# A change to a kernel

A Trainium2 kernel in raw Bass. Each change is traced through the code before it is run; then its result is given, and at the end why.

## The inputs

From the reference program:

~~~python
kernel_name = 'mk_flamingo_gated_d1_seqx_r4_f0c29f'
~~~

The reference program's inputs, by name, type and shape:

~~~text
x: float32 [64, 128, 512]
ctx_2048: float32 [64, 128, 512]
g_xattn: float32 [1]
g_ffn: float32 [1]
L0_xattn_Wh: float32 [4, 128, 128]
L0_xattn_wg_w: float32 [512, 512]
L0_xattn_wo_w: float32 [512, 512]
L0_xattn_gn_gamma: float32 [512]
L0_xattn_gn_beta: float32 [512]
L0_ffn_gate_w: float32 [1408, 512]
L0_ffn_up_w: float32 [1408, 512]
L0_ffn_down_w: float32 [512, 1408]
L0_ffn_gate_s: float32 [1408]
L0_ffn_up_s: float32 [1408]
L0_ffn_down_s: float32 [512]
~~~

## The kernel

This version passes the check below. Parts that the changes do not touch are left out, as marked.

~~~python
import numpy as np
import concourse.bass as bass
from concourse import mybir
from contextlib import ExitStack
B, S, D, H, HD, NI = 64, 128, 512, 4, 128, 11
INTER = NI * 128
NG = B // 4
LATE = B - 6
NS = 6
NP = (NG - NS) // 2
UP = 256.0
SEMAPHORES = (
# ... lines 13 to 15 left out
    + ["wys", "wyl", "x2s", "x2l"]
    + ["sres", "wld0", "wld1"]
    + ["ones", "eps", "rs", "rs2", "cthi", "ctlo", "sadd", "p15"]
    + ["wq0", "wq1", "wq2", "sst", "gst"]
    + ["p1", "p2", "p3", "p4", "p5", "p6", "p7", "p1c", "p5c", "sa", "sb", "oph", "hsh"]
    + ["sand", "opt", "opl", "oplp", "hsl", "u2", "c12", "c21", "c22", "ha", "hb"]
    + ["G", "tbx", "tbw", "tb2", "z", "v", "w", "lows", "o", "wo", "gm", "um", "dn"]
    + ["tbxh", "tbwh", "tb2h", "scaledhi", "whhi", "cthf", "zhi", "vev", "wev", "vhi", "wohi", "tg", "si", "hhi"]
    + ["st", "mv", "xn", "tbxe", "tbwe", "tb2e", "scaledlo", "whlo", "ctlf", "zlo", "acc", "and", "xlo", "lowm"]
    + ["ad", "ahi", "alo", "flag", "vlo", "wolo", "nm", "nr", "aff", "wm", "wylo", "wyb", "x2b", "x1", "st2", "mv2", "nm2", "xn2", "ds", "h", "hlo"]
    + ["mass", "bound", "lim"]
    + ["oe", "of", "gs", "top", "topd", "all", "inv", "dpk", "dmv"])
class Program:
    def __init__(self, engine, s):
        self.engine, self.s, self.seen = engine, s, {}
    def wait_ge(self, name, value):
        if self.seen.get(name, 0) < value:
            self.seen[name] = value
            self.engine.wait_ge(self.s[name], value)
RSTDS = 4 + B // 2 - 2
def xm(u, i):
    return 4 * u - 4 + i + 1
def xsplit(u, i):
# ... lines 39 to 47 stand in the diff
        return SECOND.get(event, -1)
    if q == 3:
        return 3 + HALVES[event] + (3 if HALVES[event] >= 6 else 0)
    return 5 * (q - 4) + 11 + HALVES[event]
def pairs_at(event, half):
    return [q for q in range(2, B // 2) if half_of(q, event) == half]
def residues(of, j=0):
    return {"gate": 8, "down": 14, "sums": 15 + j}[of]
PARTS = [(0, 0, 5), (1, 0, 5), (0, 5, 9), (1, 5, 9), (0, 9, NI), (1, 9, NI)] + [(i, *part) for i in range(2, 8) for part in ((0, 5), (5, NI))]
def parts_with(m, i, unit):
    n = [k for k, (tile, first, end) in enumerate(PARTS) if tile == i and first <= unit < end][0]
    return len(PARTS) * m + n + 1
def slot_free(p, n):
    g, j = divmod(n, 15)
    if j < 11:
        p.wait_ge("h", 11 * g + j + 1)
    else:
        p.wait_ge("oe", 4 * g + j - 11 + 1)
def gated_layer(nc, x, x_t, ctx_t, wh, wh_t, wg, wo, gate_t, up_t, down_t, cols, rows, decay, eye, out):
    f32, f32r, u32, i32 = mybir.dt.float32, mybir.dt.float32r, mybir.dt.uint32, mybir.dt.int32
    f16, bf16, u16 = mybir.dt.float16, mybir.dt.bfloat16, mybir.dt.uint16
    ALU = mybir.AluOpType
    ACT = mybir.ActivationFunctionType
    AX = mybir.AxisListType
    stack = ExitStack()
    with stack:
# ... lines 74 to 96 left out
        for i in range(2):
            placed(f"wyt{i}", [128, 4, 256])
        wyt = [over(f"wy_part{i}", f"wyt{i}", 0, [128, 4, 256], f16) for i in range(2)]
# ... lines 100 to 127 left out
        xr = placed("xr", [128, 8, 512])
# ... lines 129 to 195 left out
        wo_v = wo.rearrange("(k p) n -> p k n", p=128)
        chunks = [(src[128 * k:128 * k + 128, :], dst[:, k, :])
                  for first in range(2) for src, dst in ((gate_t, gate), (up_t, up)) for k in (first, first + 2)]
# ... lines 199 to 237 left out
        def wyt_of(t):
            if t in (1, 3):
                return wyt_first
            return [w[:, :, 128 * (t % 2):128 * (t % 2) + 128] for w in wyt]
        def wt_of(q):
            return xbuf[:, :, :].rearrange("p t (k n) -> p (t k) n", n=256) if q == 1 else raw[:, 2:4, :].rearrange("p t (k n) -> p (t k) n", n=256)
# ... lines 244 to 247 left out
        def turned_y(q):
            return turned[0] if q % 2 == 0 else turned_odd[0]
# ... lines 250 to 256 left out
        def _(e):
# ... lines 258 to 280 left out
                e.dma_start(dst, src).then_inc(s[f"wld{c % 2}"], 16)
            def w_store(t):
                p.wait_ge("wev", t + 1)
                e.dma_start(w_s[t // 4, :, t % 4, :], tmp[:, t % 2, :]).then_inc(s[f"wst{t % 2}"], 16)
            def low_load(c, half):
                n = 2 * c + half
                p.wait_ge("and", n)
                at = 1408 * (c - 8) + 704 * half
                e.dma_start(stg[:, :], down_flat[:, at:at + 704]).then_inc(s["lowld"], 16)
            def v_load(q):
                if q:
                    p.wait_ge("vlo", q)
                else:
                    p.wait_ge("ctlo", ctl(NG - 1, 1))
                p.wait_ge("vst0", 16 * (q + 1))
                p.wait_ge("vst1", 16 * (q + 1))
                e.dma_start(raw[:, 0:2, :], v_s[:, 2 * q:2 * q + 2, :]).then_inc(s["vld"], 16)
            def w_load(q):
                if q == 0:
                    p.wait_ge("ctlo", ctl(NG - 1, 3))
                elif q == 1:
                    p.wait_ge("sst", 64)
                    p.wait_ge("sand", 16)
# ... lines 304 to 310 stand in the diff
            def down_load(i):
                if i == 0:
                    p.wait_ge("w", B)
                    p.wait_ge("v", B)
                    p.wait_ge("ad", 1)
                rows = slice(384 * i, min(384 * i + 384, INTER))
                e.dma_start(down[:, 3 * i:min(3 * i + 3, NI), :], down_t[rows, :].rearrange("(i p) n -> p i n", p=128)).then_inc(s["dld"], 16)
# ... lines 318 to 323 stand in the diff
                        p.wait_ge("ad", 1)
                e.dma_start(xr[:, 2 * (q % 2):2 * (q % 2) + 2, :], x_v[:, 2 * q:2 * q + 2, :]).then_inc(s[f"xa{q % 2}"], 16)
            def x1_store(q):
                p.wait_ge("x1", 2 * q + 2)
                e.dma_start(x1_s[:, 2 * q:2 * q + 2, :], xr[:, 2 * (q % 2):2 * (q % 2) + 2, :]).then_inc(s[f"x1s{q % 2}"], 16)
            def residual(q):
                p.wait_ge(f"x1s{q % 2}", 16 * (q // 2 + 1))
                if q >= 2:
                    p.wait_ge(f"out{q % 2}", 16 * (q // 2))
                else:
                    p.wait_ge("alo", 1)
                e.dma_start(xr[:, 4 + 2 * (q % 2):6 + 2 * (q % 2), :], x1_s[:, 2 * q:2 * q + 2, :]).then_inc(s[f"res{q % 2}"], 16)
            def out_store(q):
                p.wait_ge("of", 2 * q + 2)
                e.dma_start(out_v[:, 2 * q:2 * q + 2, :], xr[:, 4 + 2 * (q % 2):6 + 2 * (q % 2), :]).then_inc(s[f"out{q % 2}"], 16)
            def y_out(q):
                p.wait_ge("wyb", 2 * q - 2)
                if q > 3:
                    p.wait_ge("wyl", 64 * (q - 3))
                e.dma_start(wy_s[q % 2].rearrange("t p n -> p t n"), tbuf).then_inc(s["wys"], 16)
            def x2_out(q):
                p.wait_ge("x2b", 2 * q - 2)
                e.dma_start(x2_s[q].rearrange("t p n -> p t n"), xbuf[:, :, :]).then_inc(s["x2s"], 16)
# ... lines 347 to 352 left out
            def weights_copy(o, k):
                src, first = {G1: (gate, 0), G2: (gate, 2), U2: (up, 2)}[o]
                p.wait_ge("sres", residues("gate"))
                e.dma_start(ws_s[:, :, k, o, :].rearrange("j p n -> p j n"),
                            src[:, first + k, :].rearrange("p (j n) -> p j n", n=128)).then_inc(s["gst"], 16)
            def weights_in(n):
# ... lines 359 to 362 left out
                    p.wait_ge("o", B // 2)
                if n == 1:
                    p.wait_ge("wylo", B // 2 - 2)
                    p.wait_ge("vlo", B // 2)
                if n == 2:
                    p.wait_ge("x1s0", 16 * (B // 4))
                    p.wait_ge("x1s1", 16 * (B // 4))
                if n >= 3:
                    p.wait_ge("p4", n - 2)
                    p.wait_ge("sres", residues("sums", n - 3))
                e.dma_start(wbuf[n % 3][:, :, :, :], ws_s[n % NI]).then_inc(s[f"wq{n % 3}"], 16)
            def pair_in(q):
                p.wait_ge("x2s", 16 * (q - 1))
                if q < 2 * NS + 4:
                    p.wait_ge("wo", B)
                else:
                    p.wait_ge("opl", 5 * ((q - 2 * NS) // 4))
                to = fb if q % 4 < 2 else fa
                blocks_in(x2_s[q], to[:, q % 2, :, :], "x2l")
            def blocks_in(scratch, dst, name):
                src = scratch.rearrange("t (u r) (c a j) -> a r c (t u) j", u=4, c=4, a=4)
                for a in range(4):
                    to = dst[32 * a:32 * a + 32, :, :].rearrange("r c (x j) -> r c x j", j=32)
# ... lines 386 to 392 stand in the diff
                if q > 3:
                    p.wait_ge("tb2e", q + 1)
                blocks_in(x2_s[q], turned_x2(q), "x2l")
            e.dma_start(xr[:, 0, :], x_v[:, 0, :]).then_inc(s["xt0"], 16)
            e.dma_start(xr[:, 1, :], x_v[:, 1, :]).then_inc(s["xl0"], 16)
            e.dma_start(ident[:, :], eye).then_inc(s["xt2"], 16)
            e.dma_start(xr[:, 2, :], x_v[:, 2, :]).then_inc(s["xt1"], 16)
            e.dma_start(xr[:, 3, :], x_v[:, 3, :]).then_inc(s["xl1"], 16)
            e.dma_start(wh_first[0], wh_t.rearrange("h e d -> e h d")).then_inc(s["whr"], 16)
            for k in range(4):
                e.dma_start(tmp[:, k, :], wg[128 * k:128 * k + 128, :]).then_inc(s[f"wgr{k}"], 16)
            ct_load(0, 1)
            e.dma_start(wh_first[1], wh.rearrange("h d e -> d h e")).then_inc(s["whr2"], 16)
            ct_load(0, 0)
            x_load(2)
            xt_load(2)
            x_load(3)
            xt_load(3)
            ct_load(1, 0)
            ct_load(1, 1)
            p.wait_ge("wev", 2)
            x_load(4)
            xt_load(4)
# ... lines 416 to 423 left out
            for g in range(1, NG):
# ... lines 425 to 435 left out
                if not more:
                    p.wait_ge("xlo", xsplit(B // 2 - 1, 1))
                    w_load(0)
                    v_load(1)
                    w_load(1)
                    x_again(0)
# ... lines 442 to 453 left out
                else:
                    v_load(0)
# ... lines 456 to 466 left out
            x_again(1)
            v_load(2)
            w_store(LATE + 1)
            w_store(LATE + 2)
            v_load(3)
            w_store(LATE + 3)
            w_store(LATE + 4)
            w_store(LATE + 5)
            v_load(4)
            for i in range(4):
                down_load(i)
            for g in range(NS):
                for step in range(15):
                    n = 15 * g + step
                    if step == 0 and g:
                        out_store(2 * g - 1)
                    if step == 4:
                        residual(2 * g)
                        residual(2 * g + 1)
                    if n >= 14 and n <= 74 and (n - 14) % 12 == 0:
                        c = (n - 14) // 12
                        weights_copy((G1, G2, U2)[c // 2], c % 2)
                    for half in (2 * n, 2 * n + 1):
                        for q in pairs_at("x2_out", half):
                            x2_out(q)
                        for q in pairs_at("x1_out", half):
                            x1_store(q)
                        for q in pairs_at("y_out", half):
                            y_out(q)
# ... lines 496 to 513 stand in the diff
                            for q in range(4):
                                pair_in(2 * NS + q)
                        if step in (8, 9, 10):
                            weights_in(step - 8)
                    if step == 13:
                        out_store(2 * g)
            out_store(2 * NS - 1)
            for m in range(NP):
                q = 2 * NS + 4 * m
                for j in range(NI):
                    n = NI * m + j
                    if j == 2 and m:
                        out_store(q - 1)
                    if j == 6:
                        residual(q)
                        residual(q + 1)
                    if n and j and n + 2 < NI * NP:
                        weights_in(n + 2)
                    if j == NI - 1 and m + 1 < NP:
                        weights_in(n + 3)
                    if j in (2, 4, 6, 8) and m + 1 < NP:
                        pair_in(q + 3 + j // 2)
                out_store(q)
# ... lines 537 to 548 left out
        def _(e):
            p = Program(e, s)
            def xt_hi(t):
                p.wait_ge("tbx", t + 1)
                e.copy(xt_to(t, 0), bank_x(t)).then_inc(s["tbxh"])
            def x_hi(u, half):
# ... lines 555 to 557 left out
                e.copy(unit_to(u, 0, half), unit(u, half)).then_inc(s["tbxh"])
            def ct_hi(g, h):
# ... lines 560 to 562 left out
                e.copy(ct[g % 2][0][:, h, :], raw[:, h, :]).then_inc(s["cthf"])
            def z_hi(n):
                p.wait_ge("z", n + 1)
                e.copy(zt[:, 0, n % 4, :], pz[n % 2]).then_inc(s["zhi"])
            def ct_first(h):
                p.wait_ge(f"ct{h // 2}", 16)
                e.copy(ct[0][0][:, h, :], raw[:, h, :]).then_inc(s["cthf"])
# ... lines 570 to 579 left out
            def v_out(t):
# ... lines 581 to 585 left out
                e.copy(tmp[:, 2 + t % 2, :].rearrange("p (h n) -> p h n", h=4), ps[t % 2][:, :, 0, :]).then_inc(s["vev"])
# ... lines 587 to 599 left out
            def v_hi(q):
# ... lines 601 to 607 left out
                e.copy(vs_of(q)[0], raw[:, 0:2, :]).then_inc(s["vhi"])
# ... lines 609 to 624 left out
            def affine(dst, src):
# ... lines 626 to 628 left out
            def y_affine(t):
                p.wait_ge("inv", 5)
                p.wait_ge("tbw", t + 1)
                if t >= 2:
                    p.wait_ge("wm", t - 1)
                affine(tile_of(turned[0], t), bank_y(t))
            def y_pair_affine(q):
                p.wait_ge("wyl", 64 * (q - 1))
                affine(turned_y(q), turned_y(q))
            def wy_hi(t):
                p.wait_ge("wm", t + 1)
                if t == 1:
                    p.wait_ge("v", B)
                elif t:
                    p.wait_ge("wo", t - 1)
                e.copy(wyt_of(t)[0][:, :, :], tile_of(wt_of(t // 2), t)).then_inc(s["tbwh"])
            def norm2_pair(q):
                for t in (2 * q, 2 * q + 1):
                    p.wait_ge("nm2", q - 1)
                    if t >= 6:
                        p.wait_ge("x2b", t - 5)
                    else:
                        p.wait_ge("tb2", t - 1)
                    e.activation(xn[:, t % 2, :], xr[:, t % 4, :], ACT.Identity, bias=nm2[:, t % 8:t % 8 + 1],
                                 scale=rs2[:, t % 8:t % 8 + 1]).then_inc(s["xn2"])
            def x2_hi(t):
                p.wait_ge("tb2", t + 1)
                e.copy(x2_to(t, 0), bank_y(t)).then_inc(s["tb2h"])
# ... lines 657 to 663 stand in the diff
                e.copy(x2_pair(q, 0), turned_x2(q)[:, :, :]).then_inc(s["tb2h"])
            def hidden_hi(m):
                p.wait_ge("h", m + 1)
                if m == 0:
                    p.wait_ge("w", B)
                e.copy(hid[0][m % 11], tmp[:, m % 3, :]).then_inc(s["hhi"])
            def operand_hi(m, k):
                o = (A1, B2, A2, T1, T2, T3, T4)[k]
                if k == 0 and m == 0:
                    p.wait_ge("um", NI * NS)
                elif k == 0:
                    p.wait_ge("p4", NI * m)
                if k == 0:
                    p.wait_ge("x2l", 64 * (2 * NS + 4 * m + 2))
                if k >= 3:
                    p.wait_ge("opt", 4 * m + {T1: 1, T3: 2, T2: 3, T4: 4}[o])
                e.copy(split(o, 0), before_split(o)).then_inc(s["oph"])
            def p1_copy(n):
                p.wait_ge("p1", n + 1)
                if n >= 2:
                    p.wait_ge("c21", n - 1)
                e.copy(p1b[n % 2][:, :], bank_p1[n % 2]).then_inc(s["p1c"])
            def p5_copy(n):
# ... lines 687 to 689 left out
                e.copy(p5b[n % 2][:, :], bank_p5[n % 2]).then_inc(s["p5c"])
# ... lines 691 to 702 left out
            def split_hi(m, part):
# ... lines 704 to 708 left out
                else:
                    p.wait_ge("wo", B)
                    p.wait_ge("wylo", B // 2 - 2)
                    p.wait_ge("tb2e", 2 + 2 * NS)
                    p.wait_ge("x2s", 16 * (B // 2 - 2))
                e.copy(hsp[t % 2][0][:, i0:i1, :], hall[:, i0:i1, 128 * i:128 * i + 128]).then_inc(s["hsh"])
            def down_pack(i):
                if i == 0:
                    p.wait_ge("dld", 64)
                    p.wait_ge("o", 4)
                    p.wait_ge("wo", 4)
                e.copy(down_first[:, 3 * i:min(3 * i + 3, NI), :], down[:, 3 * i:min(3 * i + 3, NI), :].bitcast(bf16)[:, :, 1::2]).then_inc(s["dpk"])
# ... lines 721 to 751 left out
            e.copy(whs[:, 0, :, :], wh_first[1]).then_inc(s["whhi"])
# ... lines 753 to 776 left out
            for g in range(1, NG):
# ... lines 778 to 790 left out
                else:
                    v_hi(0)
# ... lines 793 to 836 left out
            v_hi(1)
# ... lines 838 to 843 left out
            v_hi(2)
# ... lines 845 to 850 left out
            v_hi(3)
# ... lines 852 to 857 left out
            def attention(half):
                for q in pairs_at("hi", half):
                    wy_pair_hi(q)
                for q in pairs_at("v_hi", half):
                    if q + 1 < B // 2:
                        v_hi(q + 1)
                for q in pairs_at("normal", half):
                    y_normal(2 * q)
                    y_normal(2 * q + 1)
                for q in pairs_at("affine", half):
                    y_pair_affine(q)
                for q in pairs_at("norm2", half):
# ... lines 870 to 908 left out
        def _(e):
            p = Program(e, s)
            def stats(t):
# ... lines 912 to 920 left out
            def norm(t):
# ... lines 922 to 925 left out
                e.tensor_scalar(xn[:, t % 2, :], xr[:, t % 4, :], mv[:, t % 8, 0:1], rs[:, t % 8:t % 8 + 1],
                                ALU.subtract, ALU.mult).then_inc(s["xn"])
            def xt_lo(t):
                p.wait_ge("tbxh", t + 1)
                e.tensor_tensor(xt_to(t, 1), bank_x(t), xt_to(t, 0), ALU.subtract).then_inc(s["tbxe"])
            def normal(u, steps=(0, 1)):
                p.wait_ge("tbx", u + 3)
                p.wait_ge(f"xt{(u - 2) % 3}", 16 * ((u - 2) // 3 + 2))
                for i in steps:
                    op, value = ((ALU.subtract, ptb[:, 0:2, :]), (ALU.mult, ptb[:, 2:4, :]))[i]
# ... lines 936 to 940 left out
            def z_lo(n):
                p.wait_ge("zhi", n + 1)
                e.tensor_tensor(zt[:, 1, n % 4, :], pz[n % 2], f(zt[:, 0, n % 4, :]), ALU.subtract).then_inc(s["zlo"])
# ... lines 944 to 959 left out
            def wg_lo(k):
                p.wait_ge("scaledhi", k + 2)
                e.scalar_tensor_tensor(wgs[1][:, k, :], tmp[:, k, :], lim[:, 5:6], wgs[0][:, k, :], ALU.mult, ALU.subtract).then_inc(s["scaledlo"])
# ... lines 963 to 969 left out
            def scale_tops():
                p.wait_ge("cols", 16)
                scales = colsb[:, 0:2 * NI].rearrange("p (c i) -> p c i", c=2)
                affine = colsb[:, 2 * NI + 2:2 * NI + 10].rearrange("p (c k) -> p c k", c=2)
                e.scalar_tensor_tensor(mags[:, :, :], scales, -1.0, scales, ALU.mult, ALU.max).then_inc(s["all"])
# ... lines 975 to 977 left out
                e.scalar_tensor_tensor(gb[:, :, :], affine, -1.0, affine, ALU.mult, ALU.max).then_inc(s["all"])
# ... lines 979 to 981 left out
                e.scalar_tensor_tensor(gb[:, 0, :], gb[:, 0, :], D ** 0.5, gb[:, 1, :], ALU.mult, ALU.add).then_inc(s["all"])
                p.wait_ge("all", 22)
                e.tensor_tensor(gb[:, 0, :], gb[:, 0, :], wo_lim[:, 0, :], ALU.mult).then_inc(s["all"])
# ... lines 985 to 989 left out
            def scale_powers():
# ... lines 991 to 993 left out
                e.scalar_tensor_tensor(inv[:, 0:2], inv[:, 4:6], 4.0, inv[:, 6:8], ALU.mult, ALU.mult).then_inc(s["all"])
                e.tensor_scalar(inv[:, 10:11], inv[:, 8:9], inv[:, 9:10], lim[:, 4:5], ALU.mult, ALU.mult).then_inc(s["all"])
                p.wait_ge("all", 27)
                e.tensor_tensor(inv[:, 2:3], inv[:, 0:1], inv[:, 1:2], ALU.mult).then_inc(s["all"])
# ... lines 998 to 1001 left out
                e.tensor_scalar(inv[:, 11:12], inv[:, 10:11], D * 2.0 ** -14, None, ALU.mult).then_inc(s["all"])
# ... lines 1003 to 1007 left out
                affine = colsb[:, 2 * NI + 2:2 * NI + 10].rearrange("p (c k) -> p c k", c=2)
                factors = wo_lim[:, 0:1, :].broadcast_to((128, 2, 4))
                e.scalar_tensor_tensor(gb[:, :, :], affine, inv[:, 13:14], factors, ALU.mult, ALU.mult).then_inc(s["inv"])
# ... lines 1011 to 1029 left out
            def v_lo(q):
                p.wait_ge("vhi", q + 1)
                e.tensor_tensor(vs_of(q)[1], raw[:, 0:2, :], f(vs_of(q)[0]), ALU.subtract).then_inc(s["vlo"])
# ... lines 1033 to 1038 left out
            def wo_lo(k):
                p.wait_ge("wohi", 2 * k + 2)
                e.scalar_tensor_tensor(wos[1][k], wo_from(k), wo_lim[:, 1, k:k + 1], wos[0][k], ALU.mult, ALU.subtract).then_inc(s["wolo"])
            def wg_top(k):
                e.tensor_reduce(wg_max[:, k:k + 1], wgs[0][:, k, :], AX.X, ALU.max, apply_absolute_value=True).then_inc(s["lim"])
            def y_stats(t):
                p.wait_ge("o", t // 2 + 1)
                e.bn_stats(st[:, t % 4, :], po[:, :, t % 2, :]).then_inc(s["st"])
                p.wait_ge("st", B + t + 1)
                e.bn_aggr(mv[:, t % 8, :], st[:, t % 4, :]).then_inc(s["mv"])
            def y_normal(t):
                p.wait_ge("rs", RSTDS + t + 1)
                p.wait_ge("mv", B + t + 1)
                if t >= 2:
                    p.wait_ge("tbw", t - 1)
                e.tensor_scalar(nbuf[:, t % 2, :].rearrange("p (a n) -> p a n", a=2), po[:, :, t % 2, :],
                                mv[:, t % 8, 0:1], rs[:, t % 8:t % 8 + 1], ALU.subtract, ALU.mult).then_inc(s["nr"])
            yb_read = [("vst1", 16 * (B // 2))]
            def y_blocks(t):
                p.wait_ge("nr", t + 1)
                if t >= 6:
                    p.wait_ge("wys", 16 * (t // 2 - 2))
                else:
                    p.wait_ge("alo", 1)
                e.transpose(tbuf[:, t % 2, :], nbuf[:, t % 2, :]).then_inc(s["wyb"])
            def wy_mul(t):
                p.wait_ge("aff", t + 1)
                p.wait_ge(f"wl{t // 2 % 2}", 16)
                wt = tile_of(wt_of(t // 2), t)
                e.tensor_tensor(wt, wt, tile_of(turned[0], t), ALU.mult).then_inc(s["wm"])
# ... lines 1069 to 1075 stand in the diff
                                ALU.subtract).then_inc(s["tbwe"])
            def x1(t):
                p.wait_ge("wo", t + 1)
                p.wait_ge(f"xa{t // 2 % 2}", 16 * (t // 4 + 1))
                p.wait_ge("inv", 6)
                e.scalar_tensor_tensor(xr[:, t % 4, :], py(t), tgx[:, 0:1], xr[:, t % 4, :], ALU.mult, ALU.add).then_inc(s["x1"])
            def stats2(t):
                p.wait_ge("x1", t + 1)
                e.bn_stats(st2[:, t % 4, :], xr[:, t % 4, :]).then_inc(s["st2"])
                p.wait_ge("st2", t + 1)
                e.bn_aggr(mv2[:, t % 8, :], st2[:, t % 4, :]).then_inc(s["mv2"])
            def norm2(t):
                p.wait_ge("rs2", t + 1)
                p.wait_ge("mv2", t + 1)
                p.wait_ge("x1", t + 1)
                if t >= 2:
                    p.wait_ge("tb2", t - 1)
                e.tensor_scalar(xn[:, t % 2, :], xr[:, t % 4, :], mv2[:, t % 8, 0:1], rs2[:, t % 8:t % 8 + 1],
                                ALU.subtract, ALU.mult).then_inc(s["xn2"])
            def x2_lo(t):
                p.wait_ge("tb2h", t + 1)
                e.tensor_tensor(x2_to(t, 1), bank_y(t), x2_to(t, 0), ALU.subtract).then_inc(s["tb2e"])
            def x2_blocks(t):
                p.wait_ge("xn2", t + 1)
# ... lines 1100 to 1102 left out
            def x2_pair_lo(q):
                p.wait_ge("tb2h", q + 3)
                e.tensor_tensor(x2_pair(q, 1), turned_x2(q)[:, :, :], x2_pair(q, 0), ALU.subtract).then_inc(s["tb2e"])
            def combine(m, k):
                a1, a2, b1, b2 = fa[:, :, 0:2, :], fa[:, :, 2:4, :], fb[:, :, 0:2, :], fb[:, :, 2:4, :]
                dst, x, y = ((a1, b1, a1), (b1, b2, b1), (b2, b2, a1), (a2, a2, b2))[k]
                p.wait_ge("opl", 5 * m + 1)
                if k >= 2:
                    p.wait_ge("oplp", 2 * m + k - 1)
                p.wait_ge("opt", 4 * m + k)
                p.wait_ge("x2l", 64 * (2 * NS + 4 * m + 2))
                e.tensor_tensor(dst, x, y, ALU.subtract).then_inc(s["opt"])
            def operand_lo(m, k):
                o = (A1, B2, A2, T1, T2, T3, T4)[k]
                p.wait_ge("oph", 7 * m + k + 1)
                e.tensor_tensor(split(o, 1), before_split(o), split(o, 0), ALU.subtract).then_inc(s["oplp" if k in (1, 2) else "opl"])
            def prepare_beside(m, i):
                if i == 0:
                    operand_lo(m, 0)
                if i == 1:
                    combine(m, 0)
                if i == 2:
                    operand_lo(m, 1)
                if i == 3:
                    operand_lo(m, 3)
                    combine(m, 1)
                if i == 4:
                    combine(m, 2)
                if i == 5:
                    operand_lo(m, 2)
                    operand_lo(m, 4)
                if i == 6:
                    operand_lo(m, 5)
            def prepare(m, stage):
                if stage == 0:
                    operand_lo(m, 0)
# ... lines 1139 to 1146 stand in the diff
                    combine(m, 3)
                if stage == 3:
                    operand_lo(m, 6)
            def u2(n):
                p.wait_ge("p6", n + 1)
                p.wait_ge("p1c", n + 1)
                if n:
                    p.wait_ge("c12", n)
                else:
                    p.wait_ge("um", NI * NS)
                e.tensor_tensor(u2b[:, :], bank_p6[n % 2], p1b[n % 2][:, :], ALU.add).then_inc(s["u2"])
            def c12(n):
                p.wait_ge("p3", n + 1)
                p.wait_ge("u2", n + 1)
                if n:
                    p.wait_ge("sb", n)
                e.tensor_tensor(c12b[:, :], bank_p5[n % 2], u2b[:, :], ALU.add).then_inc(s["c12"])
            def c22(n):
                p.wait_ge("p7", n + 1)
                p.wait_ge("p15", n + 1)
                if n:
                    p.wait_ge("hb", n)
                e.tensor_tensor(c22b, bank_p6[n % 2], p5b[n % 2][:, :], ALU.add).then_inc(s["c22"])
# ... lines 1170 to 1179 left out
            def hidden_of(n, src, gates, half, name):
                j = n % NI
                p.wait_ge("dmv", 6)
                e.scalar_tensor_tensor(hall[:, j, 512 * half:512 * half + 512], src, colsb[:, NI + j:NI + j + 1], gates,
                                       ALU.mult, ALU.mult).then_inc(s[name])
# ... lines 1185 to 1195 left out
            def hidden(g, j):
# ... lines 1197 to 1200 left out
                e.scalar_tensor_tensor(tmp[:, m % 3, :], banks[2 * (n % 2) + 1], colsb[:, NI + j:NI + j + 1], tmp[:, m % 3, :],
                                       ALU.mult, ALU.mult).then_inc(s["h"])
            def finish(t):
# ... lines 1204 to 1206 left out
                e.tensor_tensor(yb, down_bank(t), ds[:, :], ALU.mult).then_inc(s["oe"])
# ... lines 1208 to 1210 left out
                e.tensor_tensor(xr[:, 4 + t % 4, :], xr[:, 4 + t % 4, :], yb, ALU.add).then_inc(s["of"])
            stats(0)
            stats(1)
            norm(0)
            stats(2)
            norm(1)
            stats(3)
# ... lines 1218 to 1227 left out
            e.scalar_tensor_tensor(gs_[1][:, :, :].rearrange("p h n -> p (h n)"), banks[0], lim[:, 1:2],
                                   gs_[0][:, :, :].rearrange("p h n -> p (h n)"), ALU.mult, ALU.subtract).then_inc(s["scaledlo"])
# ... lines 1230 to 1235 left out
            stats(4)
            stats(5)
            p.wait_ge("whhi", 1)
            e.tensor_tensor(whs[:, 1, :, :], wh_first[1], f(whs[:, 0, :, :]),
                            ALU.subtract).then_inc(s["whlo"])
            stats(6)
            z_lo(2)
            stats(7)
            z_lo(3)
            normal(2)
            v_acc(0)
            normal(3)
            v_acc(1)
            stats(8)
            stats(9)
            v_acc(2)
            v_acc(3)
            for g in range(1, NG):
# ... lines 1254 to 1256 left out
                if more:
                    normal(2 * g + 2, (0,))
                z_lo(4 * g + 2)
                z_lo(4 * g + 3)
                if more:
                    normal(2 * g + 2, (1,))
                if g == 14:
                    low_weights(11, 1)
                if g == 1:
                    stats(10)
                    stats(11)
                if more and g - 1 in (7, 8, 9, 10, 12, 13, 14):
                    low_sums(*((0, 1), (0, 3), (1, 1), (1, 3), (2, 1), (2, 3), (3, 2))[(7, 8, 9, 10, 12, 13, 14).index(g - 1)])
                if n + 4 < B:
                    stats(n + 4)
# ... lines 1272 to 1275 left out
                if not more:
                    v_lo(0)
# ... lines 1278 to 1281 left out
                normal(2 * g + 3)
                if n + 5 < B:
                    stats(n + 5)
# ... lines 1285 to 1295 left out
                if n + 6 < B:
                    stats(n + 6)
# ... lines 1298 to 1302 left out
                if n + 7 < B:
                    stats(n + 7)
# ... lines 1305 to 1313 left out
            e.scalar_tensor_tensor(xr[:, 7, :].rearrange("p (h n) -> p h n", h=4), acc, lim[:, 0:1],
                                   xr[:, 3, :].rearrange("p (h n) -> p h n", h=4), ALU.mult, ALU.mult).then_inc(s["ad"])
            p.wait_ge("ad", 1)
            e.scalar_tensor_tensor(xr[:, 7, :], xr[:, 7, :], -1.0, xr[:, 7, :], ALU.mult, ALU.max).then_inc(s["ad"])
# ... lines 1318 to 1320 left out
            e.scalar_tensor_tensor(a_sb[1][:, :], xr[:, 7, :], 1.0, f(a_sb[0][:, :]), ALU.max,
                                   ALU.subtract).then_inc(s["alo"])
# ... lines 1323 to 1327 left out
            y_stats(0)
            y_stats(1)
            y_normal(0)
            v_lo(1)
            y_normal(1)
            wy_mul(0)
            y_stats(2)
            wy_lo(0)
            y_stats(3)
            y_normal(2)
            wy_mul(1)
            y_normal(3)
            wy_lo(1)
            p.wait_ge("tg", 1)
            e.tensor_tensor(tgx[:, :], tg[:, 0:1], inv[:, 12:13], ALU.mult).then_inc(s["inv"])
            x1(0)
            wy_mul(2)
            stats2(0)
            wy_lo(2)
            v_lo(2)
            wy_mul(3)
            norm2(0)
            x1(1)
            wy_lo(3)
            stats2(1)
            x1(2)
            stats2(2)
            norm2(1)
            x2_lo(0)
            x1(3)
            stats2(3)
# ... lines 1359 to 1367 stand in the diff
            p.wait_ge("tg", 1)
            p.wait_ge("inv", 1)
            e.tensor_scalar(ds[:, :], ds[:, :], tg[:, 1:2], inv[:, 3:4], ALU.mult, ALU.mult).then_inc(s["ds"])
            e.tensor_scalar(colsb[:, 0:NI], colsb[:, 0:NI], 1.0 / UP, None, ALU.mult).then_inc(s["gs"])
            p.wait_ge("inv", 2)
            e.tensor_scalar(colsb[:, NI:2 * NI], colsb[:, NI:2 * NI], inv[:, 2:3], 1.0 / UP, ALU.mult, ALU.mult).then_inc(s["gs"])
            for g in range(NS):
                for step in range(15):
                    if 1 <= step <= 11:
                        hidden(g, step - 1)
                    if step == 0 and g:
                        finish(4 * g - 1)
                    if step >= 12:
                        finish(4 * g + step - 12)
                    if g + 1 < NS and step == 11:
# ... lines 1383 to 1394 stand in the diff
                        for q in pairs_at("mul", half):
                            wy_pair_mul(q)
                        for q in pairs_at("v_lo", half):
                            if q + 1 < B // 2:
                                v_lo(q + 1)
                        for q in pairs_at("blocks", half):
                            y_blocks(2 * q)
                            y_blocks(2 * q + 1)
                        for q in pairs_at("stats", half):
                            y_stats(2 * q)
                            y_stats(2 * q + 1)
                        for q in pairs_at("x1", half):
                            for t in (2 * q, 2 * q + 1):
                                x1(t)
                                stats2(t)
            for m in range(NP):
                t = 4 * NS + 8 * m
                finish(t - 1)
                if m:
                    combine(m, 3)
                for j in range(NI):
                    n = NI * m + j
                    if j:
# ... lines 1418 to 1434 left out
        def _(e):
            p = Program(e, s)
            powers = [0]
            def power(dst, var, eps, name, scale=None):
                if scale is None:
                    e.tensor_scalar(dst, var, eps, None, ALU.add).then_inc(s["eps"])
                else:
                    e.tensor_scalar(dst, var, eps, scale, ALU.add, ALU.mult).then_inc(s["eps"])
# ... lines 1443 to 1445 left out
            def minus_mean(dst, mean, std, name):
                e.tensor_tensor(dst, mean, std, ALU.mult).then_inc(s["eps"])
                powers[0] += 1
                p.wait_ge("eps", powers[0])
                e.tensor_scalar(dst, dst, -1.0, None, ALU.mult).then_inc(s[name])
            def rstd(t):
# ... lines 1452 to 1459 left out
            def x_lo(u, half):
                p.wait_ge("tbxh", 4 + xsplit(u, half))
                e.tensor_tensor(unit_to(u, 1, half), unit(u, half), unit_to(u, 0, half), ALU.subtract).then_inc(s["xlo"])
            def ct_lo(g, h):
# ... lines 1464 to 1466 left out
                e.tensor_tensor(ct[g % 2][1][:, h, :], raw[:, h, :], f(ct[g % 2][0][:, h, :]), ALU.subtract).then_inc(s["ctlo"])
# ... lines 1468 to 1472 left out
                p.wait_ge("mv", B + 2 * q + 2)
                power(rs[:, i:i + 2], mv[:, i:i + 2, 1], 1e-3, "rs")
                p.wait_ge("rs", RSTDS + q + 3)
                minus_mean(nm[:, i:i + 2], mv[:, i:i + 2, 0], rs[:, i:i + 2], "nm")
            def rstd2(t):
                p.wait_ge("mv2", t + 1)
                power(rs2[:, t % 8:t % 8 + 1], mv2[:, t % 8, 1:2], 1e-5, "rs2", UP ** -2)
            def rstd2_pair(q):
                i = 2 * q % 8
                p.wait_ge("mv2", 2 * q + 2)
                power(rs2[:, i:i + 2], mv2[:, i:i + 2, 1], 1e-5, "rs2", UP ** -2)
                p.wait_ge("rs2", q + 3)
                minus_mean(nm2[:, i:i + 2], mv2[:, i:i + 2, 0], rs2[:, i:i + 2], "nm2")
            def ct_split(g, h):
                p.wait_ge(f"ct{h // 2}", 16 * (g + 1))
                if g >= 2:
                    p.wait_ge("v", 4 * g - 4)
                hi, lo = ct[g % 2][0][:, h, :], ct[g % 2][1][:, h, :]
                e.tensor_copy(hi, raw[:, h, :]).then_inc(s["cthi"])
                p.wait_ge("cthi", ctl(g, h))
                e.tensor_tensor(lo, raw[:, h, :], f(hi), ALU.subtract).then_inc(s["ctlo"])
            def ct_first(h):
                p.wait_ge("cthf", h + 1)
# ... lines 1496 to 1502 stand in the diff
                cols = (slice(0, 768), slice(768, INTER))[half]
                g1, g2, u1, u2 = [f(w[:, i, cols]).rearrange("p (j n) -> p j n", n=128)
                                  for w, i in ((gate, k), (gate, 2 + k), (up, k), (up, 2 + k))]
                to = [sums[u % 2][:, 0:(6, 5)[half], o, :] for o in range(4)]
                p.wait_ge("wld0", 32 * (k + 1))
                p.wait_ge("wld1", 32 * (k + 1))
                p.wait_ge("G", 1)
                p.wait_ge("whlo", 1)
                if u >= 2:
                    p.wait_ge("sst", 16 * (u - 1))
                    p.wait_ge("sand", 4 * (u - 1))
                p.wait_ge("sadd", n)
                x, y, op = ((u1, u2, ALU.add), (to[0], g1, ALU.subtract), (g1, u1, ALU.subtract), (g2, to[1], ALU.subtract))[o]
                e.tensor_tensor(to[o], x, y, op).then_inc(s["sadd"])
            def residue(part):
                e.tensor_tensor(lower(part), part, upper(part), ALU.subtract).then_inc(s["sres"])
            def weights_residue(c):
                p.wait_ge("sadd", 8 + 8 * (c // 4))
                p.wait_ge("and", 2 * c + 2)
                p.wait_ge("all", 2 * c + 2)
                residue(chunks[c][1])
            def down_residue(i):
                p.wait_ge("dld", 64)
                residue(down[:, 2 * i:min(2 * i + 2, NI), :].rearrange("p i n -> p (i n)"))
            def sums_residue(n):
                p.wait_ge(f"wq{n % 3}", 16 * (n // 3 + 1))
                whole = wbuf[n % 3][:, :, :, :].rearrange("p k o n -> p k (o n)")
                low, high = [wbuf[n % 3][:, :, :, :].rearrange("p k o n -> p (k o n)").bitcast(dt).rearrange("p (k m) -> p k m", k=2)
                             [:, :, 256 * S1 + first::2] for dt, first in ((f16, 0), (bf16, 1))]
                e.tensor_tensor(low, whole[:, :, 128 * S1:], high, ALU.subtract).then_inc(s["sres"])
# ... lines 1533 to 1536 left out
            def operand_lo(m, k):
                o = (A1, B2, A2)[k]
                p.wait_ge("oph", 7 * m + k + 1)
                e.tensor_tensor(split(o, 1), before_split(o), split(o, 0), ALU.subtract).then_inc(s["oplp"])
            def split_lo(m, part):
# ... lines 1542 to 1544 left out
                e.tensor_tensor(hsp[t % 2][1][:, i0:i1, :], hall[:, i0:i1, 128 * i:128 * i + 128],
                                hsp[t % 2][0][:, i0:i1, :], ALU.subtract).then_inc(s["hsl"])
            def hidden_lo(m):
                p.wait_ge("hhi", m + 1)
                e.tensor_tensor(hid[1][m % 11], tmp[:, m % 3, :], hid[0][m % 11], ALU.subtract).then_inc(s["hlo"])
# ... lines 1550 to 1553 left out
            rstd(0)
            rstd(1)
            rstd(2)
            rstd(3)
# ... lines 1558 to 1608 left out
            rstd2(0)
            rstd2(1)
            rstd2(2)
            rstd2(3)
            y_rstd_pair(2)
            def attention(half):
                for q in pairs_at("rstd", half):
                    y_rstd_pair(q)
                for q in pairs_at("lo", half):
                    wy_pair_lo(q)
                for q in pairs_at("rstd2", half):
# ... lines 1620 to 1651 left out
        def _(e):
# ... lines 1653 to 1748 left out
            def x2_t(t):
                p.wait_ge("xn2", t + 1)
# ... lines 1751 to 1755 left out
            def wo_mm(t, ks):
                if 0 in ks:
                    p.wait_ge("tbwe", t + 1)
                    p.wait_ge("wolo", 12)
                    p.wait_ge(*{0: ("wev", LATE + 1), 1: ("wev", LATE + 2)}.get(t, ("x1", t - 1)))
                for k in ks:
                    last = three(py(t), [q[:, k, :] for q in wyt_of(t)], [q[k] for q in wos], k, 4)
                if 3 in ks:
                    last.then_inc(s["wo"])
            def wo_pair(q):
                p.wait_ge("tbwh", q + 3)
                p.wait_ge(*{2: ("tb2e", 4)}.get(q, ("x1", 2 * q)))
# ... lines 1768 to 1771 left out
                p.wait_ge("wylo", q - 1)
                for t in (2 * q, 2 * q + 1):
                    for k in range(4):
                        last = e.matmul(py(t), wyt_of(t)[1][:, k, :], wos[0][k], start=False, stop=(k == 3))
                    last.then_inc(s["wo"])
# ... lines 1777 to 1791 left out
            def attention(half):
                for q in pairs_at("o", half):
                    o(q)
                for q in pairs_at("wo", half):
# ... lines 1796 to 1820 left out
            def down_mm(exact, g, t):
# ... lines 1822 to 1831 left out
                for first, end in ((0, NI - 1), (NI - 1, NI)) if t == 0 else ((0, NI),):
                    if end == NI:
                        p.wait_ge("hlo", 11 * g + 11)
                    for part in range(2):
                        if part and end == NI:
                            attention(2 * n + 1)
                        for i in range(first, end):
# ... lines 1839 to 1886 left out
            def down_of(exact, t):
                if t < 4 * NS + 2:
                    p.wait_ge("x1", B)
# ... lines 1890 to 1897 left out
                for runs in ((((0, 5),), ((5, 9),), ((9, NI),)) if tile < 2 else (((0, 5), (5, NI)),)):
# ... lines 1899 to 1901 left out
                    for part in range(2):
                        for first, end in runs:
                            for i in range(first, end):
# ... lines 1905 to 2046 left out
            before = dict(p.seen)
# ... lines 2048 to 2059 left out
def kernel(x, ctx_2048, g_xattn, g_ffn, L0_xattn_Wh, L0_xattn_wg_w, L0_xattn_wo_w, L0_xattn_gn_gamma, L0_xattn_gn_beta,
# ... lines 2061 to 2067 left out
    c = {k: _np.asarray(v) for k, v in dict(
        x=x, ctx=ctx_2048, gx=g_xattn, gf=g_ffn, wh=L0_xattn_Wh, wg=L0_xattn_wg_w, wo=L0_xattn_wo_w,
        gamma=L0_xattn_gn_gamma, beta=L0_xattn_gn_beta, gw=L0_ffn_gate_w, uw=L0_ffn_up_w, dw=L0_ffn_down_w,
        gs=L0_ffn_gate_s, us=L0_ffn_up_s, ds=L0_ffn_down_s).items()}
    arrays = {
# ... lines 2073 to 2078 left out
        "in_wo": laid(c["wo"]),
# ... lines 2080 to 2096 left out
~~~

## The check

Each version is built for the chip and then run in the instruction-level simulator with its race detector on. The run must end, and the outputs must be finite and agree with the reference within bounds. A version can fail by a data race, a semaphore race, a deadlock, NaN or inf, wrong values, a read of memory that it has not written, or a refusal by the build. The simulator fills memory that was never written with NaN and refuses most reads of bytes that still belong to an earlier tile.

## Change 1, to the kernel above

~~~diff
--- before.py
+++ after.py
@@ -39,9 +39,9 @@
     return 2 * u - 4 + i + 1
 def ctl(g, h):
     return 4 * g + h - 1
-HALVES = dict(o=0, stats=0, rstd=0, v_hi=1, normal=2, v_lo=2, blocks=3, v_load=3, y_out=4, y_in=6, w_load=7, affine=9, mul=10,
-              x_again=11, hi=11, lo=11, wo=14, x1=14, rstd2=14, x1_out=16, norm2=17, blocks2=18, x2_out=19)
-SECOND = dict(blocks=0, y_out=1, y_in=3, w_load=4, affine=9, mul=11, x_again=9, hi=12, lo=12, wo=15, x1=15, rstd2=15, x1_out=17, norm2=17,
+HALVES = dict(o=0, stats=0, rstd=0, v_hi=1, normal=2, v_lo=2, blocks=3, v_load=3, y_out=4, y_in=6, w_load=6, affine=9, mul=10,
+              x_again=9, hi=11, lo=11, wo=14, x1=14, rstd2=14, x1_out=16, norm2=17, blocks2=18, x2_out=19)
+SECOND = dict(blocks=0, y_out=1, y_in=3, w_load=0, affine=9, mul=11, x_again=9, hi=12, lo=12, wo=15, x1=15, rstd2=15, x1_out=17, norm2=17,
               blocks2=18, x2_out=20)
 def half_of(q, event):
     if q == 2:
@@ -304,7 +304,7 @@
                 elif q == 2:
                     p.wait_ge("tbwe", 2)
                 else:
-                    p.wait_ge("wylo", q - 2)
+                    p.wait_ge("wm", q + 2)
                 p.wait_ge("wst0", 32 * (q // 2 + 1))
                 p.wait_ge("wst1", 32 * (q // 2 + 1))
                 e.dma_start(wt_of(q), w_s[q // 2, :, :, 256 * (q % 2):256 * (q % 2) + 256]).then_inc(s[f"wl{q % 2}"], 16)
@@ -318,6 +318,7 @@
             def x_again(q):
                 if q >= 2:
                     p.wait_ge(f"x1s{q % 2}", 16 * (q // 2))
+                    p.wait_ge("xn2", 2 * q - 2)
                 else:
                     p.wait_ge("mv", 2 * q + 62)
                     if q:
@@ -386,7 +387,7 @@
                     e.dma_start(to, src[a]).then_inc(s[name], 16)
             def y_in(q):
                 p.wait_ge("wys", 16 * (q - 1))
-                p.wait_ge("wm", q + 1 if q > 3 else 4)
+                p.wait_ge(*(("wylo", q - 3) if q > 3 else ("wm", 4)))
                 blocks_in(wy_s[q % 2], turned_y(q), "wyl")
             def x2_in(q):
                 p.wait_ge("x2s", 16 * (q - 1))
@@ -496,18 +497,18 @@
                         for q in pairs_at("v_load", half):
                             if 2 < q < B // 2 - 2:
                                 v_load(q + 2)
-                        for q in pairs_at("y_in", half):
-                            y_in(q)
                         for q in pairs_at("w_load", half):
                             w_load(q)
                         for q in pairs_at("x_again", half):
                             x_again(q)
+                        for q in pairs_at("y_in", half):
+                            y_in(q)
                     if g == 0 and step == 1:
                         x1_store(0)
                         x1_store(1)
-                    if g + 1 < NS and step == (7 if g else 10):
+                    if g + 1 < NS and step == (2 if g else 10):
                         x2_in(2 * g + 2)
-                    if g + 1 < NS and step == (9 if g else 13):
+                    if g + 1 < NS and step == (5 if g else 13):
                         x2_in(2 * g + 3)
                     if g == NS - 1:
                         if step == 6:
@@ -657,7 +658,7 @@
             def wy_pair_hi(q):
                 p.wait_ge("wm", q + 3)
                 p.wait_ge("wo", 2 * q if q > 2 else 3)
-                e.copy(wyt[0][:, :, :], wt_of(q)).then_inc(s["tbwh"])
+                e.copy(wyt[0][:, :, :], turned_y(q)[:, :, :]).then_inc(s["tbwh"])
             def x2_pair_hi(q):
                 p.wait_ge("x2l", 64 * (q - 1))
                 p.wait_ge("um", 11 * (q // 2))
@@ -1069,7 +1070,7 @@
             def wy_pair_mul(q):
                 p.wait_ge("aff", q + 3)
                 p.wait_ge(f"wl{q % 2}", 16 * (q // 2 + 1))
-                e.tensor_tensor(wt_of(q), wt_of(q), turned_y(q)[:, :, :], ALU.mult).then_inc(s["wm"])
+                e.tensor_tensor(turned_y(q)[:, :, :], wt_of(q), turned_y(q)[:, :, :], ALU.mult).then_inc(s["wm"])
             def wy_lo(t):
                 p.wait_ge("tbwh", t + 1)
                 e.tensor_tensor(wyt_of(t)[1][:, :, :], tile_of(wt_of(t // 2), t), wyt_of(t)[0][:, :, :],
@@ -1139,8 +1140,6 @@
                     combine(m, 0)
                 if stage == 1:
                     operand_lo(m, 3)
-                    combine(m, 1)
-                    combine(m, 2)
                 if stage == 2:
                     operand_lo(m, 4)
                     operand_lo(m, 5)
@@ -1359,9 +1358,9 @@
             norm2(2)
             x2_lo(1)
             norm2(3)
+            y_stats(4)
             x2_lo(2)
             x2_lo(3)
-            y_stats(4)
             y_stats(5)
             v_lo(3)
             p.wait_ge("rows", 16)
@@ -1383,12 +1382,16 @@
                         x2_pair_lo(2 * g + 2)
                     if g + 1 < NS and step == (13 if g else 14):
                         x2_pair_lo(2 * g + 3)
+                    if g == NS - 1 and step == 13:
+                        combine(0, 1)
+                        combine(0, 2)
                     if g == NS - 1 and step >= 11:
                         prepare(0, step - 11)
                     if g == NS - 1 and step >= 12:
                         down_move(2 * step - 24)
                         down_move(2 * step - 23)
-                    for half in (30 * g + 2 * step, 30 * g + 2 * step + 1):
+                    first = 30 * g + 2 * step
+                    for half in (first - 1, first, first + 1)[step not in (1, 11):2 if step in (0, 10) else 3]:
                         for q in pairs_at("blocks2", half):
                             x2_blocks(2 * q)
                             x2_blocks(2 * q + 1)
@@ -1496,7 +1499,7 @@
                 e.tensor_tensor(ct[0][1][:, h, :], raw[:, h, :], f(ct[0][0][:, h, :]), ALU.subtract).then_inc(s["ctlf"])
             def wy_pair_lo(q):
                 p.wait_ge("tbwh", q + 3)
-                e.tensor_tensor(wyt[1][:, :, :], wt_of(q), wyt[0][:, :, :], ALU.subtract).then_inc(s["wylo"])
+                e.tensor_tensor(wyt[1][:, :, :], turned_y(q)[:, :, :], wyt[0][:, :, :], ALU.subtract).then_inc(s["wylo"])
             def weight_sums(n):
                 u, o = divmod(n, 4)
                 k, half = divmod(u, 2)
~~~

### Trace

1. Diff, in order.
- HALVES and SECOND: w_load 7→6 (pair 2: 4→0), x_again 11→9.
- w_load waits `wm >= q+2` instead of `wylo >= q-2`, guarding `raw[:, 2:4]`.
- x_again gains `xn2 >= 2*q-2`, guarding xr.
- y_in waits `wylo >= q-3` for q>3 instead of `wm >= q+1`, guarding turned_y.
- sync: y_in is issued after w_load and x_again; x2_in moves from steps 7/9 to 2/5 for g>0.
- wy_pair_hi, wy_pair_mul and wy_pair_lo keep the product in turned_y(q) instead of wt_of(q).
- prepare stage 1 loses combine 1 and 2; they come at step 13 of the last group.
- y_stats(4) moves ahead of x2_lo(2).
- The vector half loop is resliced around steps 0/1 and 10/11.

2. Product buffer. wy_pair_mul now writes `turned_y(q)` from `wt_of(q)` and `turned_y(q)`. Both APs were inputs of the same instruction, so the shapes agree, and output equals in1 element for element. It waits `aff >= q+3`, so the affine write is finished. wy_pair_hi waits `wm >= q+3` and reads turned_y(q); wy_pair_lo waits `tbwh >= q+3`, which follows that. Each new read has its writer under the same name. The definition of turned's dtype is left out, so it is not guessed.

3. Is wt_of overwritten early? wt_of is `raw[:, 2:4]` for every q except 1, a single buffer. wm counts tiles 0..3 as 4 and pair q as q+3. w_load(3) waits wm 5, which is mul(2); w_load(10) waits 12, mul(9); w_load(31) waits 33, mul(30). After the change the pair multiply is the only reader for q>=2, so `p.wait_ge("wm", q + 2)` is exact. For q=2, `tbwe >= 2` covers wy_lo(0) and wy_lo(1), the last readers of pair 0; pair 1 lives in xbuf.

4. Is turned_y overwritten while hi or lo still reads it? Two buffers alternate by parity, so y_in(q) replaces pair q-2. wylo gives pair 2 the value 1, hence pair q-2 the value q-3. y_in(4) waits 1, y_in(10) waits 7, y_in(31) waits 28: exact. The lo itself waited on tbwh, so hi is covered too. y_in(2) waits wm 4, after the four single-tile multiplies that read turned[0]; y_in(3) fills the odd buffer, which no earlier pair used. Closed by `("wylo", q - 3)`.

5. Late reuse of the longer-lived turned_y: printed successors such as split_hi wait `wylo` B//2-2 = 30 (pair 31), and pair_in waits `wo` 64, which lies after wylo. weights_in(0) shows only `o`; the placement of wbuf is left out, and an `o` wait would not have covered the old reads of turned either.

6. x_again. xr rows `2*(q%2)` hold pair q-2. `xn2 >= 2*q-2` means tiles through 2q-3 are normalised: q=2 needs 2, q=3 needs 4, q=31 needs 60. The x1 store is still awaited. Could sync hang? For general q in sync half numbers, x_again is at 5(q-4)+20; x1_out(q-2) is at 5(q-4)+17 and norm2(q-2) at 5(q-4)+18. For q=4 these are 20 against 17 and 17; for q=5, 25 against 22 and 23; for q=3, 15 after the x1_store at step 1. Producers come first everywhere.

7. Other sync order. w_load(q) and y_in(q) share half 5(q-4)+17. w_load now comes first and waits for mul(q-1), which sits at vector half 5(q-4)+16 and depends on y_in(q-1) and w_load(q-1), both issued already. For q=3 both are at half 12 and mul(2) is at 11. w_load(2) at half 0 needs tbwe 2, from the prologue. y_in(q) needs lo(q-2) at 5(q-4)+12, or 12 and 17 for y_in(4) and y_in(5) at 17 and 22. No cycle.

8. wl semaphores: w_load(q) and w_load(q-1) use different names. w_load(q) waits for mul(q-1), which the vector queue issues after mul(q-2), the wait on that same name. Counts 16*(q//2+1) stay unambiguous.

9. x2_in earlier. x2_in(4) at step 2 of g=1 (half 34) needs x2_out(4) at half 30, and tb2e 5, pair 2's lo in g=0. x2_in(5) at step 5 (half 40) needs x2_out(5) at half 35 and tb2e 6, pair 3's lo at step 14 of g=0. x2_in(11) in g=4 has far more margin. Can pair 5's increments satisfy the `x2l >= 192` meant for pair 4? x2_pair_hi(4) belongs to step 11 of group 1, so in step order it stood after both loads at steps 7 and 9 as well. The move adds no overlap with that wait that was not present; the counts remain 192 then 256. Any ordering detail on one queue is outside the printed lines.

10. Half loop. `[step not in (1, 11):2 if step in (0, 10) else 3]`: steps 0 and 10 give (first); steps 1 and 11 give three halves; the rest give two. Half 30g+1 runs in step 1 and 30g+21 in step 11, none lost or doubled. For q>=4, halves 1 mod 5 carry stats and mul on vector, so these are postponed behind hidden(g,0) or hidden(g,10). Does hidden wait on them? It needs the gate and up products of PE unit 0 or 10. The consumer hi is at half 2 or 22 on scalar, wo at 25, so PE reaches those later. Scalar's gate order within step 1 or 11 is left out, a point not provable here. The gpsimd rstd simply waits longer for mv.

11. combine 1 and 2. At step 13 they run before prepare(0, 2). combine(0,1) needs opl 1 and opt 1; operand_lo(0,0) and combine(0,0) are at stage 0. combine(0,2) needs oplp 1 and opt 2. operand_hi T2 (k=4) needs opt 3 and T3 needs opt 2; operand_lo(0,4) and (0,5) follow both combines in the vector queue. The data order a1, b1, b2, a2 is unchanged. finish(21) at step 13 comes before the combines and waits on PE; nothing printed makes that PE work wait for T2.

12. y_stats(4) before x2_lo(2): it needs o 3. Could o(2) sit behind tb2e 3 on PE? wo_pair(2) waits tb2e 4, but o for q=2 is event -1, in the prologue; its exact place is left out. x2_lo(1), which two alternating banks would need for x2_t(3), is still ahead. The st and mv counts keep their order.

13. Weighing: every buffer whose lifetime moved has an exact replacement count. The riskiest new access is y_in overwriting the product in turned_y, closed by `wylo >= q-3`. Remaining doubt is a hang through hidden engine orders at steps 10 and 12. The forecast is a pass.

Verdict before the run: it passes the check (chance of passing: 77 in 100).

### Result

The version passed the check. It also gave the right result on a Trainium2 chip.

## Why change 1 passed

A near version failed with a data race:

~~~text
RaceCondition: Single-core race (core 0)
WRITE(xr) without proper synchronization with prior op READ(xr) which is Activation instruction #547, but this WRITE is only synchronized with Activation instructions through #544. The current op is SDMA packets on HWDGE queue of SP (qSPDynamicHW) engines 0,1,2,3,4,5,6,7,8,9,10,11,12,13,14,15 (#193 on engine 0).
Prior Instruction I-2751 : ACT Activation wait:S[s_x2b]>=1 out=[dt.float32@xn_set:[[1024, 128], [1, 512]]] in=[dt.float32@xr_set+1024:[[4096, 128], [1, 512]], dt.float32@nm2_set+6:[[8, 128], [1, 1]], dt.float32@rs2_set+6:[[8, 128], [1, 1]], 0] func=ActivationFunctionType.Identity  update:S[s_xn2]++1
[cut]
~~~

From that version to this one:

~~~diff
--- before.py
+++ after.py
@@ -41,5 +41,5 @@
     return 4 * g + h - 1
 HALVES = dict(o=0, stats=0, rstd=0, v_hi=1, normal=2, v_lo=2, blocks=3, v_load=3, y_out=4, y_in=6, w_load=6, affine=9, mul=10,
-              x_again=8, hi=11, lo=11, wo=14, x1=14, rstd2=14, x1_out=16, norm2=17, blocks2=18, x2_out=19)
+              x_again=9, hi=11, lo=11, wo=14, x1=14, rstd2=14, x1_out=16, norm2=17, blocks2=18, x2_out=19)
 SECOND = dict(blocks=0, y_out=1, y_in=3, w_load=0, affine=9, mul=11, x_again=9, hi=12, lo=12, wo=15, x1=15, rstd2=15, x1_out=17, norm2=17,
               blocks2=18, x2_out=20)
@@ -319,4 +319,5 @@
                 if q >= 2:
                     p.wait_ge(f"x1s{q % 2}", 16 * (q // 2))
+                    p.wait_ge("xn2", 2 * q - 2)
                 else:
                     p.wait_ge("mv", 2 * q + 62)
~~~

The easiest break is `x_again(q)`, which overwrites the `xr` slots of pair q-2 while ScalarE may still read them in `norm2_pair`. The `x1s` wait covers the `x1` writes and their store, but not that second read.

The near version shows this. I-2751 waits `x2b` >= 1 and reads `xr_set+1024` and `nm2_set+6`, so it is t = 6, pair 3, slot 2. The write is likely `x_again(5)`: its wait 32 on `x1s1` proves only `x1_store(3)`.

The two versions differ in two lines:
- `p.wait_ge("xn2", 2 * q - 2)` gives 8 for q = 5, so tiles 0 to 7 are normalised.
- `x_again` 8→9 moves `x_again(5)` from half 24 to 25. There `x2_out(3)` is issued earlier in the same half. It waits `x2b` >= 4, and `x2_blocks(7)` waits `xn2` >= 8.

Either line seems to suffice; neither was run alone. In the kernel before the change, `x2_out(3)` at half 25 stood before `x_again(5)` at 27, which protected the read.

The product buffer holds by `wm` and `wylo`. The rule, that an overwrite must wait for the last reader on another engine, comes from the code and the message.

The trace in hindsight. The forecast was right. Step 6 decided it: `xn2` 2q-2 covers tiles through 2q-3, and 20 against 17 and 18 recounts correctly, so SP does not stall on a later producer. Step 13 ranked `y_in` above this reuse, though the near version broke at `xr`. Steps 2 (dtype of turned), 5 (`wbuf` placement), 10 (scalar gate order) and 12 (place of `o(2)`, alternating banks) rest on left-out lines. The pass settles the doubts about a hang in steps 10 and 12 for this build, in the simulator and by the correct chip run.

To carry over. When a DMA that refills a buffer is moved earlier on its queue, list every reader of the old contents on other engines, and check whether an earlier wait on that queue covered one of them only by position.
